# Batch boundaries of the edge sort's window fetches and moves, and the order of the last batches on the gpsimd queue

A Trainium2 kernel in raw Bass, reviewed for correctness before it was run.

## The reference

~~~python
import numpy as np
import jax
import jax.numpy as jnp
def _softmax(x, axis=-1):
    return jax.nn.softmax(x, axis=axis)
def _gelu(x):
    return jax.nn.gelu(x, approximate=True)
def _silu(x):
    return jax.nn.silu(x)
def _sigmoid(x):
    return jax.nn.sigmoid(x)
def _layernorm(x, axis=-1, eps=1e-05):
    m = jnp.mean(x, axis=axis, keepdims=True)
    v = jnp.var(x, axis=axis, keepdims=True)
    return (x - m) / jnp.sqrt(v + eps)
def _scatter_add(tgt, idx, src, axis=0):
    return tgt.at[idx].add(src)
def _segment_sum(src, seg, n):
    return jax.ops.segment_sum(src, seg, n)
kernel_name = 'mk_gps_d1_gnn_r8_b361db'
def setup_inputs(seed: int=0):
    np.random.seed(seed)
    _w = jnp.asarray
    def _rec_inputs():
        import jax
        import jax.numpy as jnp
        _gk = jax.random.key(seed)
        x = -0.0003713 + 1 * jax.random.normal(jax.random.fold_in(_gk, 1), (6250, 256), jnp.float32)
        src = jax.random.randint(jax.random.fold_in(_gk, 2), (100000,), 0, 6250, jnp.int32)
        dst = jax.random.randint(jax.random.fold_in(_gk, 3), (100000,), 0, 6250, jnp.int32)
        _o = jnp.argsort(dst, stable=True)
        src = src[_o]
        dst = dst[_o]
        edge_weight = -7.32377e-05 + 0.176746 * jax.random.normal(jax.random.fold_in(_gk, 12), (100000,), jnp.float32)
        return (x, src, dst, edge_weight)
    x, src, dst, edge_weight = _rec_inputs()
    def _L0_gnn_setup():
        import jax, jax.numpy as jnp
        import numpy as np
        N_NODES = 6250
        NNZ = 200000
        D_FEAT = 256
        key = jax.random.key(seed)
        k_x, k_v, k_r, k_c = jax.random.split(key, 4)
        x = jax.random.normal(k_x, (N_NODES, D_FEAT), dtype=jnp.float32)
        std = 1.0 / np.sqrt(NNZ / N_NODES)
        values = jax.random.normal(k_v, (NNZ,), dtype=jnp.float32) * std
        row = jax.random.randint(k_r, (NNZ,), 0, N_NODES, dtype=jnp.int64)
        col = jax.random.randint(k_c, (NNZ,), 0, N_NODES, dtype=jnp.int64)
        return {'x': x, 'values': values, 'row': row, 'col': col}
    _L0_gnn_all = _L0_gnn_setup()
    _L0_gnn_in = {k: v for k, v in _L0_gnn_all.items() if k in ()}
    del _L0_gnn_all
    def _L0_mix_setup():
        import jax, jax.numpy as jnp
        import numpy as np
        A, Bc, Cc = (0.5, 1.0, 1.0)
        H = 8
        EPS = 1e-12
        def _normalize(t):
            n = jnp.linalg.norm(t, axis=-1, keepdims=True)
            return t / jnp.maximum(n, EPS)
        key = jax.random.key(seed)
        ks = jax.random.split(key, 5)
        B, N, C = (8, 256, 256)
        D = C // H
        x = jax.random.normal(ks[0], (B, N, C), dtype=jnp.float32)
        Wqkv = jax.random.normal(ks[1], (3 * H * D, C), dtype=jnp.float32) * 0.02
        bqkv = jnp.zeros((3 * H * D,), dtype=jnp.float32)
        Wproj = jax.random.normal(ks[2], (C, H * D), dtype=jnp.float32) * 0.02
        bproj = jnp.zeros((C,), dtype=jnp.float32)
        temperature = jnp.ones((1, H, 1, 1), dtype=jnp.float32)
        return {'x': x, 'Wqkv': Wqkv, 'bqkv': bqkv, 'Wproj': Wproj, 'bproj': bproj, 'temperature': temperature}
    _L0_mix_all = _L0_mix_setup()
    _L0_mix_in = {k: v for k, v in _L0_mix_all.items() if k in ('Wqkv', 'bqkv', 'Wproj', 'bproj', 'temperature')}
    del _L0_mix_all
    def _L0_ffn_setup():
        import jax, jax.numpy as jnp
        import numpy as np
        B, S, H, F, E, K = (8, 512, 256, 512, 16, 2)
        EPS = 1e-05
        key = jax.random.key(seed)
        ks = jax.random.split(key, 9)
        sc = 0.02
        return {'x': jax.random.normal(ks[0], (B, S, H), dtype=jnp.float32), 'gate_w': jax.random.normal(ks[1], (H, E), dtype=jnp.float32) * sc, 'gate_b': jnp.zeros((E,), dtype=jnp.float32), 'w1': jax.random.normal(ks[2], (E, H, F), dtype=jnp.float32) * sc, 'b1': jnp.zeros((E, F), dtype=jnp.float32), 'w2': jax.random.normal(ks[3], (E, F, H), dtype=jnp.float32) * sc, 'b2': jnp.zeros((E, H), dtype=jnp.float32), 'gamma': jnp.ones((H,), dtype=jnp.float32), 'beta': jnp.zeros((H,), dtype=jnp.float32)}
    _L0_ffn_all = _L0_ffn_setup()
    _L0_ffn_in = {k: v for k, v in _L0_ffn_all.items() if k in ('gate_w', 'gate_b', 'w1', 'b1', 'w2', 'b2', 'gamma', 'beta')}
    del _L0_ffn_all
    return {'x': x, 'src': src, 'dst': dst, 'edge_weight': edge_weight, 'L0_mix_Wqkv': _L0_mix_in['Wqkv'], 'L0_mix_bqkv': _L0_mix_in['bqkv'], 'L0_mix_Wproj': _L0_mix_in['Wproj'], 'L0_mix_bproj': _L0_mix_in['bproj'], 'L0_mix_temperature': _L0_mix_in['temperature'], 'L0_ffn_gate_w': _L0_ffn_in['gate_w'], 'L0_ffn_gate_b': _L0_ffn_in['gate_b'], 'L0_ffn_w1': _L0_ffn_in['w1'], 'L0_ffn_b1': _L0_ffn_in['b1'], 'L0_ffn_w2': _L0_ffn_in['w2'], 'L0_ffn_b2': _L0_ffn_in['b2'], 'L0_ffn_gamma': _L0_ffn_in['gamma'], 'L0_ffn_beta': _L0_ffn_in['beta']}
def reference(x, src, dst, edge_weight, L0_mix_Wqkv, L0_mix_bqkv, L0_mix_Wproj, L0_mix_bproj, L0_mix_temperature, L0_ffn_gate_w, L0_ffn_gate_b, L0_ffn_w1, L0_ffn_b1, L0_ffn_w2, L0_ffn_b2, L0_ffn_gamma, L0_ffn_beta):
    import jax
    import jax.numpy as jnp
    def _L0_gnn_ref(x, values, row, col):
        import jax, jax.numpy as jnp
        import numpy as np
        N_NODES = 6250
        NNZ = 200000
        D_FEAT = 256
        msgs = values[:, None] * x[col]
        out = jax.ops.segment_sum(msgs, row, num_segments=N_NODES)
        return out
    def _L0_mix_ref(x, Wqkv, bqkv, Wproj, bproj, temperature):
        import jax, jax.numpy as jnp
        import numpy as np
        A, Bc, Cc = (0.5, 1.0, 1.0)
        H = 8
        EPS = 1e-12
        def _normalize(t):
            n = jnp.linalg.norm(t, axis=-1, keepdims=True)
            return t / jnp.maximum(n, EPS)
        B, N, C = x.shape
        D = C // H
        scale = float(D) ** 0.25
        qkv = (x @ Wqkv.T + bqkv).reshape(B, N, 3, H, D)
        qkv = jnp.transpose(qkv, (2, 0, 3, 1, 4))
        q, k, v = (qkv[0], qkv[1], qkv[2])
        q = q * scale
        v1 = jnp.concatenate([jnp.ones((B, H, N, 1), dtype=v.dtype), v], axis=-1)
        qn = _normalize(q) * (scale * temperature)
        kn = _normalize(k) * scale
        vN = v1 / N
        kv_mod = jnp.einsum('bhni,bhnj,bhne->bhije', kn, kn, vN)
        kv = jnp.einsum('bhnd,bhne->bhde', kn, vN)
        vsum = jnp.sum(vN, axis=-2)[:, :, None, :]
        y = A * jnp.einsum('bhni,bhnj,bhije->bhne', qn, qn, kv_mod) + scale ** 2 * Bc * jnp.einsum('bhnd,bhde->bhne', qn, kv) + scale ** 4 * Cc * vsum
        y_norm, y = (y[..., :1], y[..., 1:])
        y = y / y_norm
        out = jnp.transpose(y, (0, 2, 1, 3)).reshape(B, N, H * D)
        return out @ Wproj.T + bproj
    def _L0_ffn_ref(x, gate_w, gate_b, w1, b1, w2, b2, gamma, beta):
        import jax, jax.numpy as jnp
        import numpy as np
        B, S, H, F, E, K = (8, 512, 256, 512, 16, 2)
        EPS = 1e-05
        gate_logits = x @ gate_w + gate_b
        topk_vals, topk_idx = jax.lax.top_k(gate_logits, K)
        topk_w = jax.nn.softmax(topk_vals, axis=-1)
        h = jax.nn.relu(jnp.einsum('bsh,ehf->bsef', x, w1) + b1)
        expert_out = jnp.einsum('bsef,efh->bseh', h, w2) + b2
        sel = jnp.take_along_axis(expert_out, topk_idx[:, :, :, None], axis=2)
        moe = jnp.sum(topk_w[..., None] * sel, axis=2)
        y = x + moe
        mu = jnp.mean(y, axis=-1, keepdims=True)
        var = jnp.var(y, axis=-1, keepdims=True)
        return (y - mu) / jnp.sqrt(var + EPS) * gamma + beta
    xn = _layernorm(x, axis=-1)
    x = x + _L0_gnn_ref(xn, edge_weight, src, dst) + _L0_mix_ref(xn[None], L0_mix_Wqkv, L0_mix_bqkv, L0_mix_Wproj, L0_mix_bproj, L0_mix_temperature)[0]
    x = x + _L0_ffn_ref(_layernorm(x, axis=-1)[None], L0_ffn_gate_w, L0_ffn_gate_b, L0_ffn_w1, L0_ffn_b1, L0_ffn_w2, L0_ffn_b2, L0_ffn_gamma, L0_ffn_beta)[0]
    return x
_drawn_inputs = setup_inputs
def setup_inputs(seed=0):
    import zlib
    import numpy as np
    out = dict(_drawn_inputs(seed))
    spreads = {'L0_mix_bqkv': (0.0, 0.311),
     'L0_mix_bproj': (0.0, 0.1),
     'L0_mix_temperature': (1.0, 0.6),
     'L0_ffn_gate_b': (0.0, 0.1),
     'L0_ffn_b1': (0.0, 0.787),
     'L0_ffn_b2': (0.0, 0.1),
     'L0_ffn_gamma': (1.0, 0.2),
     'L0_ffn_beta': (0.0, 0.1)}
    factors = {'L0_mix_Wqkv': 27.416}
    for name, (base, spread) in spreads.items():
        noise = np.random.default_rng([zlib.crc32(name.encode()), seed]).standard_normal(out[name].shape)
        drawn = base * np.exp(spread * noise) if base else spread * noise
        out[name] = jnp.asarray(drawn.astype(out[name].dtype))
    for name, factor in factors.items():
        out[name] = (out[name] * factor).astype(out[name].dtype)
    return out
~~~

## The kernel before

This version passed the check below.

Parts that the change does not touch are left out, as marked.

~~~python
from contextlib import ExitStack
import concourse.bass as bass
from concourse import mybir
ALU = mybir.AluOpType
ACT = mybir.ActivationFunctionType
AX = mybir.AxisListType
F32 = mybir.dt.float32
I32 = mybir.dt.int32
BF16 = mybir.dt.bfloat16
U32 = mybir.dt.uint32
P = 128
N = 6250
E = 100000
C = 256
H, D = 8, 32
X = 16
F = 512
FC = F // P
NT = 50
NP = NT * P
EB = 8
GB = 12
NBK = 49
CT = 16
NCH = 49
ET = NCH * CT
assert ET * P >= E and NBK * P >= N
NB = 104
NRB = NB * EB // 64
assert NRB * 64 == NB * EB
DUMMY = 1024 * P
SPREAD = (N - P) // (P - 1)
assert SPREAD * (P - 1) + P - 1 < N
CW = CT * P + P
WID = NBK * CT
TG = 112
NTG = WID // TG
assert TG * NTG == WID and TG % CT == 0
BEND = [7, 14, 21, 28, 35, 42, 47, 49]
OHA = 6
CAP = (ET + 4) * P
LW = DUMMY + NBK * CAP
ROWS = 1 << 16
assert (DUMMY + NBK * CAP) // P < ROWS and NBK * ROWS + ROWS < 1 << 24 and DUMMY // P >= 2 * (NB * EB // 2) + 128
BIG = 16384
DW = 48
NK = NBK
QB = 4
NQB = (NK + QB - 1) // QB
SKIP = 3
KE = 4
KP = (NK - SKIP) * KE
EP = 416
assert EP % 2 == 0 and 2 * EP <= NB * EB and 2 * EP * P >= E + NBK * (P - 1)
TILES = -(-E // P)
OCTS, QUADS, PAIRED = (-(-(TILES - k * NBK) // (k + 1)) * (k + 1) // 2 for k in (7, 3, 1))
assert OCTS % 4 == 0 and (QUADS - OCTS) % 2 == 0
FINS = (4, 2, 2, 2)
QP = KP + sum(FINS)
PERS = (9, 9)
ENT = 4 * NBK
SCALE = float(D) ** 0.25
EPS_N = 1e-12
EPS_LN = 1e-5
U = 5
NU = NT // U
R = NP + P
ZW = C + 4
FT = 113
FTL = FT + 4
assert FT >= (2 * NK * P + X * (P - 1)) // P and FT % 4 == 1
ZR = X * R + 20 * P
def unit_tiles(u):
    return min(U, NK - u * U)
def width(b):
    return min(QB, NK - QB * b)
def batch_of(c):
    return sum(c >= end for end in BEND)
def first_edge(z):
    if z >= 2 * NQB:
        return EP
    if z >= 2 * (NQB - 1):
        left = EP - QP - sum(PERS) * (NQB - 1)
        return EP - left + (z % 2) * (left // 2)
    return QP + sum(PERS) * (z // 2) + PERS[0] * (z % 2)
GAPS = 7
def gap_edges(z):
    first, n = first_edge(z), first_edge(z + 1) - first_edge(z)
    cut = [first + -(-i * n // GAPS) for i in range(GAPS + 1)]
    return [range(cut[i], cut[i + 1]) for i in range(GAPS)]
def finish_edges(i):
    return range(KP + sum(FINS[:i]), KP + sum(FINS[:i + 1]))
def pair_order():
    order = [("edge", e) for e in range(QP)]
    for z in range(2 * NQB):
        for i, gap in enumerate(gap_edges(z)):
            if i < 2 and z and z % 2 == 0:
                order.append(("proj", QB * (z // 2 - 1) + 2 * i))
            order += [("edge", e) for e in gap]
    order.append(("proj", NK - 1))
    return {what: i for i, what in enumerate(order)}
ORDER = pair_order()
PAIRS = len(ORDER)
def unit_edges(e):
    n = 4 if e < OCTS else 2 if e < QUADS else 1
    first = e - (e - (0 if e < OCTS else OCTS)) % n
    return range(first, first + n)
def sums(what, i):
    if what == "proj":
        return min(2, NK - i)
    if i != unit_edges(i)[-1]:
        return 0
    return 1 if i < PAIRED else 2
ADDS = [0]
for each in ORDER:
    ADDS.append(ADDS[-1] + sums(*each))
def banks():
    side, need, held, last, unit = {}, {}, [0, 0], 1, None
    for p, (what, i) in enumerate(ORDER):
        if what == "edge" and i != unit_edges(i)[0]:
            side[what, i] = unit
        else:
            last = 1 - (last if unit is None else unit)
            side[what, i] = last
            need[what, i] = held[last]
        held[side[what, i]] = ADDS[p + 1]
        if what == "edge":
            unit = None if sums(what, i) else side[what, i]
    return side, need
SIDE, OPEN = banks()
def program(nc, x, srcT, dstT, wT, wqkvT, bqkv, wprojT, bproj, temp, gate_w, gate_b, w1, b1T, w2, b2,
            gamma, beta, out):
    with ExitStack() as ctx:
        def sb(name, shape, dt=F32):
            return ctx.enter_context(nc.sbuf_tensor(name, shape, dt))
        def sem(name):
            return ctx.enter_context(nc.semaphore(name))
        def sems(name, n):
            return [sem(f"{name}{i}") for i in range(n)]
        ds = bass.ds
        def window(t, offset, dims):
            a = t
            return bass.AP(tensor=a.tensor, offset=a.offset + offset, ap=[list(a.ap[0])] + dims)
        xn_dram = nc.dram_tensor("xn_dram", [NK * P, C], F32).ap()
        rec_dram = nc.dram_tensor("rec_dram", [2 * LW, 1], I32).ap()
        sort_dram = nc.dram_tensor("sort_dram", [NCH * 2 * CW, 1], I32).ap()
        z_dram = nc.dram_tensor("z_dram", [ZR, ZW], F32).ap()
        sum_dram = [nc.dram_tensor(f"sum_dram{k}", [NP + P, C], F32).ap() for k in range(2)]
        acc = sb("acc", [P, NT, C])
        ident = sb("ident", [P, P])
        upper = sb("upper", [P, P])
        ones = sb("ones", [P, P])
        eps = sb("eps", [P, 1])
        gw = sb("gw", [P, 2, X])
        gb_b = sb("gb_b", [P, X])
        b1c = sb("b1c", [P, X * FC])
        iota16 = sb("iota16", [P, X])
        base16 = sb("base16", [P, X])
        mv = sb("mv", [P, NT, 2])
        rstd = sb("rstd", [P, NT])
        nbias = sb("nbias", [P, NT])
        beta_b = sb("beta_b", [P, C])
        tokU = sb("tokU", [P, U])
        idcol = sb("idcol", [P, U])
        df = sb("df", [P, U])
        ew = sb("ew", [P, U])
        wlow = sb("wlow", [P, U])
        wsum = sb("wsum", [P, U])
        wmask = sb("wmask", [P, 1])
        wslot = [sb(f"wslot{k}", [P, 1]) for k in range(4)]
        idxy = [sb(f"idxy{k}", [P, 1], I32) for k in range(4)]
        crun = sb("crun", [P, X])
        st = sb("st", [P, U, 6])
        std5 = sb("std5", [P, U])
        big = sb("big", [P, 2 * X * 1024])
        used = [0]
        def part(shape, dt=F32):
            n = 1
            for k in shape[1:]:
                n *= k
            a = big[:, used[0]:used[0] + n]
            used[0] += n
            if dt != F32:
                a = a.bitcast(dt)
            if len(shape) == 3:
                a = a.rearrange("p (a b) -> p a b", a=shape[1])
            if len(shape) == 4:
                a = a.rearrange("p (a b c) -> p a b c", a=shape[1], b=shape[2])
            return a
# ... lines 190 to 216 left out
        KX = 1 + 2 * P
# ... lines 218 to 371 left out
        FTH = -(-FTL // 2)
# ... lines 373 to 386 left out
        bank = [ctx.enter_context(nc.psum_tensor(f"bank{k}", [P, 512], F32)) for k in range(4)]
        bqk = ctx.enter_context(nc.psum_tensor("bqk", [P, 1024], F32))
        b67 = ctx.enter_context(nc.psum_tensor("b67", [P, 1024], F32))
# ... lines 390 to 505 left out
        ZST = [16 * len(range(k, NU, 3)) for k in range(3)]
        ZSC = [sum(32 * unit_tiles(u) for u in range(k, NU, 3)) for k in range(3)]
# ... lines 508 to 534 left out
        NCONST = 30
        NFIRST = 21
        NCLOAD = 16 * 9
        block = ctx.enter_context(nc.Block())
        def load_group(u):
            return u if u < 2 else 1 + u // 2
        def unit_rows(table, u, n):
            return table[u * U * P:(u + 1) * U * P, :].rearrange("(p r) c -> p r c", r=U)[:, 0:n, :]
        @block.sync
        def _(sp):
# ... lines 545 to 554 left out
            sp.dma_start(rec_dram[LW:LW + DUMMY, :].rearrange("(p r) o -> p (r o)", p=P),
                         zero[:, 0:DUMMY // P].bitcast(I32)).then_inc(s_rz, 16)
            sp.dma_start(sort_dram.rearrange("(n r) o -> n (r o)", r=CW)[:, CT * P:CW], zero[0:2 * NCH, 0:P].bitcast(I32)
                         ).then_inc(s_rz, 16)
            sp.dma_start(beta_b[:], beta.partition_broadcast(P)).then_inc(s_gb, 16)
# ... lines 560 to 566 left out
            def store_xn(u):
                sp.wait_ge(s_xn, u + 1)
                n = min(U, NK - u * U)
                sp.dma_start(xn_dram[u * U * P:(u * U + n) * P, :].rearrange("(u p) c -> p u c", p=P),
                             rows[:, u * U:u * U + n, :]).then_inc(s_xnst, 16)
            for c in range(NCH):
                if c + 1 < NU // 2:
                    for k in range(2):
# ... lines 575 to 578 left out
                    store_xn(c - 2)
                if NU + 2 <= c < 2 * NU + 2:
                    a = U * (c - NU - 2)
                    sp.dma_start(sum_dram[1][a * P:(a + U) * P, :].rearrange("(p r) c -> p (r c)", p=P), zero).then_inc(s_zz, 16)
                if c == 2 * NU + 2:
                    for k in range(2):
                        sp.dma_start(sum_dram[k][NP:NP + P, :], zero[:, 0:C]).then_inc(s_zz, 16)
                    sp.dma_start(z_dram[X * R:, :].rearrange("(r p) c -> p r c", p=P),
                                 pad0.unsqueeze(1).broadcast_to([P, 20, ZW])).then_inc(s_pz, 16)
            def load_w(m, e):
                if m == 1:
                    sp.dma_start(w1s[:, e], w1[e].rearrange("(c p) f -> p c f", p=P)).then_inc(s_w, 16)
                else:
                    sp.dma_start(w2s[:, e], w2[e].rearrange("(c p) f -> p c f", p=P)).then_inc(s_w, 16)
            for e in range(4, X):
                sp.wait_ge(s_qT, 2 * (e - 3) + 2)
                load_w(2, e)
            sp.wait_ge(s_add, ADDS[PAIRS])
            pieces = [(1, e) for e in range(X)] + [(2, e) for e in range(4)]
            per = -(-len(pieces) // NU)
            for u in range(NU):
                for m, e in pieces[per * u:per * (u + 1)]:
                    load_w(m, e)
                n = unit_tiles(u)
                sp.wait_ge(s_z, u * U + n)
                sp.dma_start(unit_rows(sum_dram[0], u, n), zt5[u % 3][:, 0:n, 0:C]).then_inc(s_zst[u % 3], 16)
            sp.wait_ge(s_dz, 4)
            sp.wait_ge(s_tab, 1)
            for e in range(X // 2):
                row = sp.value_load(tailI[0:1, e:e + 1], min_val=0, max_val=X * R - P)
                sp.dma_start(z_dram[ds(row, P), :], padrow).then_inc(s_tail, 16)
            for k in range(3):
                sp.wait_ge(s_zsc[k], ZSC[k])
            sp.wait_ge(s_tail, 16 * X)
            sp.wait_ge(s_pz, 16)
            sp.wait_ge(s_tab, 2)
            def load_z(t, k):
                row = sp.value_load(rowI[0:1, ds(t, 1)], min_val=0, max_val=ZR - P)
                sp.dma_start(zt[k], z_dram[ds(row, P), :]).then_inc(s_ztin[k], 16)
            def load_b2(t, k):
                ex = sp.value_load(expI[0:1, ds(t, 1)], min_val=0, max_val=X - 1)
                sp.dma_start(b2t[k], bass.AP(tensor=b2.tensor, offset=b2.offset + ex * C, ap=[[0, P], [1, C]])).then_inc(s_b2in[k], 16)
            for k in range(2):
                load_z(k, k)
            load_b2(0, 0)
            with sp.Fori(0, FT // 4) as i:
                for k in range(4):
                    t = 4 * i + k
                    sp.wait_ge(f_zT, t + 1)
                    sp.wait_ge(f_meta, t + 1)
                    load_z(t + 2, k % 2)
                    sp.wait_ge(f_yo, t + 2)
                    load_b2(t + 1, (k + 1) % 2)
            for k in range(2):
                sp.wait_ge(s_ztin[k], 16 * (FT // 2 + 1))
                sp.wait_ge(s_b2in[k], 16 * (FT // 2 + 1 - k))
            for k in range(4):
                sp.wait_ge(s_ysc[k], 16 * len(range(k, FT, 4)))
            sp.wait_ge(f_w, FT + 2)
            for k in range(3):
                sp.wait_ge(s_zst[k], ZST[k])
            for u in range(NU):
                n = unit_tiles(u)
                for k, a in ((0, zc[u]), (1, z1[u])):
                    sp.dma_start(a[:, 0:n, :], unit_rows(sum_dram[k], u, n)).then_inc(s_zl[load_group(u)], 16)
                if u == 0:
                    sp.dma_start(gamma_b, gamma.partition_broadcast(P)).then_inc(s_gb, 16)
            for u in range(NU):
                sp.wait_ge(s_fo, u + 1)
                n = unit_tiles(u)
                sp.dma_start(out[u * U * P:(u * U + n) * P, :].rearrange("(u p) c -> p u c", p=P), zc[u][:, 0:n, :]).then_inc(s_ost, 16)
            sp.wait_ge(s_ost, 16 * NU)
        @block.gpsimd
        def _(pool):
            n = [0]
            def done(ins):
                n[0] += 1
                ins.then_inc(s_const, 1)
            def masked(t, pattern, op, base, cm, fill, also=None):
                pool.wait_ge(s_const, n[0])
                done(pool.affine_select(out=t, in_=t, pattern=pattern, compare_op=op, fill=fill, base=base,
                                        channel_multiplier=cm))
            done(pool.memset(eps[:], EPS_LN))
            done(pool.iota(tokU[:], [[1, U]], base=0, channel_multiplier=U, allow_small_or_imprecise_dtypes=True))
            pool.memset(zero, 0.0).then_inc(s_zero, 1)
            done(pool.memset(ident[:], 0.0))
            done(pool.memset(upper[:], 1.0))
            done(pool.memset(ones[:], 1.0))
            done(pool.memset(blk, 1.0))
            done(pool.memset(vmask, 1.0))
            done(pool.iota(iota16[:], [[1, X]], base=0, channel_multiplier=0, allow_small_or_imprecise_dtypes=True))
            done(pool.iota(base16[:], [[R, X]], base=0, channel_multiplier=0, allow_small_or_imprecise_dtypes=True))
            done(pool.iota(iotaP, [[1, P]], base=0, channel_multiplier=0, allow_small_or_imprecise_dtypes=True))
            done(pool.iota(iotaBf, [[1, NBK], [0, CT]], base=0, channel_multiplier=0, allow_small_or_imprecise_dtypes=True))
            done(pool.iota(pidx, [[0, 1]], base=0, channel_multiplier=1, allow_small_or_imprecise_dtypes=True))
            done(pool.iota(pidxI, [[0, 1]], base=0, channel_multiplier=1))
            done(pool.iota(colj, [[64, NRB]], base=0, channel_multiplier=1, allow_small_or_imprecise_dtypes=True))
            done(pool.memset(hi64, 0.0))
            done(pool.memset(triF, 1.0))
            done(pool.iota(iotaC, [[1, CT]], base=BIG // P, channel_multiplier=0, allow_small_or_imprecise_dtypes=True))
            done(pool.iota(bselI, [[-(TG // CT), NTG], [1, NBK]], base=0, channel_multiplier=0, allow_small_or_imprecise_dtypes=True))
            masked(ident[:], [[-1, P]], ALU.not_equal, 0, 1, 1.0)
            masked(upper[:], [[1, P]], ALU.is_gt, 0, -1, 0.0)
            masked(triF, [[1, TG]], ALU.is_gt, 0, -1, 0.0)
            assert n[0] == NFIRST
            masked(hi64, [[0, 1]], ALU.is_ge, 63, -1, 1.0)
            masked(blk, [[-D, 4], [0, D]], ALU.is_ge, 0, 1, 0.0)
            masked(blk, [[D, 4], [0, D]], ALU.is_ge, D - 1, -1, 0.0)
            masked(vmask, [[0, 1]], ALU.is_ge, N - 1 - (NK - 1) * P, -1, 0.0)
            done(pool.iota(selR, [[1, 16], [1, D]], base=1, channel_multiplier=0, allow_small_or_imprecise_dtypes=True))
            done(pool.iota(selI, [[0, 16], [1, D]], base=0, channel_multiplier=0, allow_small_or_imprecise_dtypes=True))
            done(pool.iota(spread.rearrange("p (g r) -> p g r", r=P), [[0, DUMMY // (P * P)], [SPREAD * P, P]], base=0, channel_multiplier=P))
            done(pool.memset(pad0, 0.0))
            pool.wait_ge(s_const, n[0])
            done(pool.iota(pad0[:, C:C + 1], [[0, 1]], base=NP, channel_multiplier=1, allow_small_or_imprecise_dtypes=True))
            assert n[0] == NCONST
            pool.wait_ge(s_csumS, 3)
            pool.tensor_tensor(wshift[:, 0:2 * C], wshift[:, 0:2 * C], bqkv_b, ALU.add).then_inc(s_shift, 1)
            pool.wait_ge(s_shift, 1)
            for c in range(2):
                pool.tensor_tensor(wqkv[:, c, :], wqkv[:, c, :], wshift, ALU.add).then_inc(s_wqkv, 1)
                pool.wait_ge(s_wqkv, c + 1)
            pool.wait_ge(s_rz, 48)
            pool.wait_ge(s_B, 1)
            pool.iota(tailz[0:64, :].bitcast(I32), [[SPREAD * P, P]], base=0, channel_multiplier=P).then_inc(s_tailm, 1)
            pool.memset(tailz[64:P, :], 0.0).then_inc(s_tailm, 1)
            pool.wait_ge(s_tailm, 2)
            def fetch_batch(m):
                k, end = m % 2, BEND[m]
                first = BEND[m - 1] if m else 0
                pool.wait_ge(s_idxs, m + 1)
                for c in range(first, end):
                    pool.wait_ge(s_sort[c % 2], 16 * (c // 2 + 1))
                    if m >= 2:
                        pool.wait_ge(s_scat, 16 * BEND[m - 2])
                    pool.indirect_dma_start(out=win[7 * k + c - first].bitcast(I32), out_offset=None, in_=sort_dram,
                                            in_offset=bass.IndirectOffsetOnAxis(ap=idxg[k][:, c - first:c - first + 1], axis=0)
                                            ).then_inc(s_win[c - first], 16)
            def move(c):
                m = batch_of(c)
                j = c - (BEND[m - 1] if m else 0)
                pool.wait_ge(s_win[j], 16 * (m + 1))
                if c:
                    pool.wait_ge(s_scat, 16 * c)
                pool.indirect_dma_start(out=rec_dram, in_=win[7 * (m % 2) + j].bitcast(I32), in_offset=None,
                                        out_offset=bass.IndirectOffsetOnAxis(ap=idxs[m % 2][:, j:j + 1], axis=0)
                                        ).then_inc(s_scat, 16)
            last = len(BEND) - 1
            for m in range(last):
                fetch_batch(m)
                for c in range(BEND[m - 1] if m else 0, BEND[m] - (2 if m == last - 1 else 0)):
                    move(c)
            fetch_batch(last)
            for c in range(BEND[last - 1] - 2, NCH):
                move(c)
            pool.wait_ge(s_idxt, 1)
            pool.wait_ge(s_scat, 16 * NCH)
            pool.indirect_dma_start(out=rec_dram, in_=tailz.bitcast(I32), in_offset=None,
                                    out_offset=bass.IndirectOffsetOnAxis(ap=idxt[:, 0:1], axis=0)
                                    ).then_inc(s_scat, 16)
            pool.wait_ge(s_idxr, 1)
            pool.wait_ge(s_scat, 16 * (NCH + 1))
            rec_rows = rec_dram.rearrange("(l r) o -> l (r o)", r=P)
            for g in range(NRB):
                pool.indirect_dma_start(out=rg[g].bitcast(I32), out_offset=None, in_=rec_rows,
                                        in_offset=bass.IndirectOffsetOnAxis(ap=idxr[:, g:g + 1], axis=0)
                                        ).then_inc(s_rg[g // 2], 16)
            pool.wait_ge(s_xnst, 16 * NU)
            for t in range(2 * EP):
                if t % 64 == 0:
                    pool.wait_ge(s_recs, t // 64 + 1)
                if t >= GB and t % 2 == 0:
                    pool.wait_ge(s_pair, ORDER["edge", (t - GB) // 2] + 1)
                pool.indirect_dma_start(out=gx[t % GB], out_offset=None, in_=xn_dram,
                                        in_offset=bass.IndirectOffsetOnAxis(ap=dstA[:, t:t + 1], axis=0)
                                        ).then_inc(s_gath[t // 2 % (GB // 2)], 16)
            def scatter_z(u, k):
                pool.wait_ge(s_idxz, u + 1)
                pool.sem_inc(s_here, 1)
                for j in range(unit_tiles(u)):
                    for m in range(2):
                        pool.indirect_dma_start(out=z_dram, in_=zt5[k][:, j, :], in_offset=None,
                                                out_offset=bass.IndirectOffsetOnAxis(ap=idxz[k][:, j, m:m + 1], axis=0)
                                                ).then_inc(s_zsc[k], 16)
            pool.wait_ge(s_gst, 1)
            pool.memset(padrow, 0.0).then_inc(s_dz, 1)
            pool.iota(thr, [[P, NT]], base=0, channel_multiplier=0, allow_small_or_imprecise_dtypes=True).then_inc(s_dz, 1)
            pool.iota(tau, [[1, FTL]], base=0, channel_multiplier=0, allow_small_or_imprecise_dtypes=True).then_inc(s_dz, 1)
            pool.wait_ge(s_dz, 3)
            pool.iota(padrow[:, C:C + 1], [[0, 1]], base=NP, channel_multiplier=1, allow_small_or_imprecise_dtypes=True).then_inc(s_dz, 1)
            for u in range(NU):
                scatter_z(u, u % 3)
            pool.wait_ge(s_gb, 16)
            for k in range(3):
                pool.wait_ge(s_zst[k], ZST[k])
            for t in range(FT):
                pool.wait_ge(f_ys, t + 1)
                if t >= 2:
                    pool.wait_ge(s_ysc[(t - 2) % 4], 16 * ((t - 2) // 4 + 1))
                pool.indirect_dma_start(out=sum_dram[t % 2], in_=yo[t % 4], in_offset=None,
                                        out_offset=bass.IndirectOffsetOnAxis(ap=idxy[t % 4][:, 0:1], axis=0),
                                        compute_op=ALU.add).then_inc(s_ysc[t % 4], 16)
                if 4 <= t < 4 + NK:
                    mine = acc[:, t - 4, :]
                    pool.tensor_tensor(mine, mine, beta_b[:], ALU.add).then_inc(s_xb, 1)
            pool.wait_ge(s_gb, 32)
            for u in range(NU):
                pool.wait_ge(s_fn, u + 1)
                n = unit_tiles(u)
                pool.tensor_tensor(zc[u][:, 0:n, :], zc[u][:, 0:n, :], gamma_b.unsqueeze(1).broadcast_to([P, n, C]), ALU.mult).then_inc(s_gm, 1)
        @block.scalar
        def _(act):
            act.dma_start(wqkv, wqkvT.rearrange("(c p) n -> p c n", p=P)).then_inc(s_cload, 16)
            act.dma_start(wproj, wprojT.rearrange("(c p) n -> p c n", p=P)).then_inc(s_cload, 16)
            act.dma_start(bqkv_b, bqkv[0:2 * C].partition_broadcast(P)).then_inc(s_cload, 16)
            act.dma_start(bvT, bqkv[2 * C:3 * C].rearrange("(c p) -> p c", p=P), allow_slow_non_contiguous=True).then_inc(s_cload, 16)
            act.dma_start(bproj_b, bproj.partition_broadcast(P)).then_inc(s_cload, 16)
            act.dma_start(temp_b, temp.partition_broadcast(P)).then_inc(s_cload, 16)
            act.dma_start(gb_b[:], gate_b.partition_broadcast(P)).then_inc(s_cload, 16)
            act.dma_start(gw[:], gate_w.rearrange("(c p) n -> p c n", p=P)).then_inc(s_cload, 16)
            act.dma_start(b1c[:], b1T).then_inc(s_cload, 16)
            act.sem_inc(f_zTe, 2)
            act.sem_inc(f_hTe, 2)
            act.wait_ge(s_const, 1)
            def answer(q, out_, in_, func, **kw):
                act.wait_ge(s_ask, q + 1)
                act.activation(out_, in_, func, **kw).then_inc(s_act, 1)
            NORM_ASKS = 2 * NU
            def unit_root(u, q):
                answer(q, std5[:], mv[:, ds(u * U, U), 1:2].rearrange("p u o -> p (u o)"), ACT.Sqrt, bias=eps[:])
            def norm_rows(u):
                act.wait_ge(s_ask, 2 * u + 2)
                for j in range(min(U, NK - u * U)):
                    t = u * U + j
                    row = rows[:, ds(t, 1), :].rearrange("p o c -> p (o c)")
                    a = act.activation(row, acc[:, ds(t, 1), :].rearrange("p o c -> p (o c)"), ACT.Identity, scale=rstd[:, ds(t, 1)], bias=nbias[:, ds(t, 1)])
                a.then_inc(s_xn, 1)
            act.wait_ge(s_const, NCONST)
            def sort_totals(c):
                act.wait_ge(s_tt, c + 1)
                if c >= 2:
                    act.wait_ge(s_tot, c - 1)
                act.activation(ttS[c % 2][0:TG, 0:NTG], ps_tt, ACT.Copy).then_inc(s_ttS, 1)
            def sort_table(c):
                m = batch_of(c)
                act.wait_ge(s_tot, c + 1)
                if m >= 2:
                    act.wait_ge(s_idxs, m - 1)
                act.activation(ntab[m % 2][:, c - (BEND[m - 1] if m else 0), :], ps_tot, ACT.Copy).then_inc(s_totS, 1)
            def sort_perm(c):
                act.wait_ge(s_perm, c + 1)
                if c >= 2:
                    act.wait_ge(s_fold, c - 1)
                act.activation(perm4[c % 2], ps_perm, ACT.Copy).then_inc(s_perm4, 1)
            def sort_fold(c):
                act.wait_ge(s_fold, c + 1)
                if c >= 2:
                    act.wait_ge(s_sort[c % 2], 16 * (c // 2))
                act.activation(permC[c % 2][0:32, :], ps_fold, ACT.Copy).then_inc(s_foldS, 1)
            def sort_slots(c):
                act.wait_ge(s_pk, c + 1)
                if c >= 2:
                    act.wait_ge(s_perm, c - 1)
                for t in range(OHA):
                    act.activation(ohs[c % 2][:, t, :], iotaP, ACT.Square, scale=-1.0, bias=pkF[c % 2][:, 1, t:t + 1]
                                   ).then_inc(s_oha0, 1)
                act.wait_ge(s_oha0, OHA * (c + 1))
                mine = ohs[c % 2][:, 0:OHA, :]
                act.activation(mine, mine, ACT.Relu, scale=-1.0, bias=ones[:, 0:1]).then_inc(s_oha, 1)
            sort_totals(0)
            sort_table(0)
            for i, (lo, hi) in enumerate(((0, 512), (512, 3 * C))):
                act.wait_ge(s_csum, i + 1)
                act.activation(wshift[:, lo:hi], ps_csum[:, 0:hi - lo], ACT.Copy, scale=-1.0 / C).then_inc(s_csumS, 1)
            act.activation(bqkv_b, bqkv_b, ACT.Copy, scale=1.0 / C).then_inc(s_csumS, 1)
            for c in range(NCH):
                if c:
                    sort_perm(c - 1)
                if c < NCH - 1:
                    sort_totals(c + 1)
                sort_slots(c)
                if c < NCH - 1:
                    sort_table(c + 1)
                if c:
                    sort_fold(c - 1)
                if c < NU:
                    unit_root(c, 2 * c)
                if 0 < c <= NU:
                    norm_rows(c - 1)
            sort_perm(NCH - 1)
            sort_fold(NCH - 1)
            def offsets(q):
                if 4 * q < 2 * EP:
                    if 4 * q >= 2 * EB:
                        act.wait_ge(s_pair, ORDER["edge", 2 * q - EB + 1] + 1)
                    act.wait_ge(s_recs, NRB)
                    for t in range(4 * q, 4 * q + 4):
                        act.activation(wd[t % (2 * EB)], iotaP, ACT.Square, scale=-1.0, bias=locA[:, t:t + 1]).then_inc(s_off, 1)
            def evac_xT(s, k):
                act.wait_ge(s_xTp, s + 1)
                act.activation(xT[k], ps_xT.rearrange("p (c n) -> p c n", c=2), ACT.Identity, bias=ones[:, 0:1]).then_inc(s_xT, 1)
            def key_turn(s):
                k = s % 2
                if s >= SKIP:
# ... lines 883 to 1039 left out
        def _(v):
# ... lines 1041 to 1050 left out
            def link(ins):
                mark(ins)
                join()
            def loop(first, last, body):
                start = base[0] + n[0]
                per = body_steps[body]
                with v.Fori(first, last) as i:
                    base[0], n[0] = start + (i - first) * per, 0
                    body(i, False)
                    assert n[0] == per, n[0]
                base[0], n[0] = start + (last - first) * per, 0
            def flat(a):
                return a.rearrange("p o c -> p (o c)")
# ... lines 1064 to 1097 left out
            def places(m):
                k = m % 2
                first = BEND[m - 1] if m else 0
                w = BEND[m] - first
                v.wait_ge(s_totS, BEND[m])
                if m:
                    at = mark(v.tensor_copy(brun[:, 0, :], brun[:, BEND[m - 1] - (BEND[m - 2] if m > 1 else 0), :]))
                    need(at)
                N_ = ntab[k][:, 0:w, 0:NBK]
                S_ = ntab[k][:, 0:w, NBK:2 * NBK]
# ... lines 1108 to 1145 left out
                if m >= 2:
                    v.wait_ge(s_scat, 16 * BEND[m - 2])
                at = mark(v.scalar_tensor_tensor(out=idxg[k][:, 0:w], in0=offs[:, 0, 0:w], scalar=float(first * 2 * CW),
                                                 in1=gbase[:, 0:w], op0=ALU.add, op1=ALU.add))
# ... lines 1150 to 1152 left out
            def sort_chunk(c):
# ... lines 1154 to 1156 left out
                v.tensor_reduce(rawI, ps_rank[k].rearrange("p (b t) -> p t b", t=CT), AX.X, ALU.max).then_inc(s_pos, 1)
                if c + 2 < NCH:
                    count(c + 2)
                v.wait_ge(s_pos, c + 1)
# ... lines 1161 to 1178 left out
                m = batch_of(c)
                if c + 1 == BEND[m]:
                    places(m)
                join()
# ... lines 1183 to 1236 left out
            def sort_finish():
                last = brun[:, BEND[-1] - BEND[-2], :]
                mark(v.scalar_tensor_tensor(out=jsel, in0=iotaP[:, 0:NBK], scalar=colp, in1=last, op0=ALU.is_equal, op1=ALU.mult, accum_out=off))
                link(v.tensor_tensor(fsel, last, bbase, ALU.subtract))
                v.tensor_tensor(idxt[:], off, tailw, ALU.add).then_inc(s_idxt, 1)
                classes = [slice(NBK * i, NBK * (i + 1)) for i in range(4)]
# ... lines 1243 to 1259 left out
                mark(v.tensor_scalar(fbeg[:, ENT - 1:ENT], frow[:, ENT - 1:ENT], -float(NBK * ROWS), None, ALU.add))
                v.wait_ge(s_perm, NCH)
                join()
                for g in range(NRB):
# ... lines 1264 to 1502 left out
            def combine_front(u):
                n = unit_tiles(u)
                v.wait_ge(s_zl[load_group(u)], 32 if u < 2 else 64)
                link(v.tensor_tensor(zc[u][:, 0:n, :], zc[u][:, 0:n, :], z1[u][:, 0:n, :], ALU.add))
                row_stats(lambda j: zc[u][:, j, :], u, n)
# ... lines 1508 to 1518 left out
            sort_setup()
            for c in range(NCH):
                sort_chunk(c)
                if c == 0:
# ... lines 1523 to 1625 left out
        def _(pe):
# ... lines 1627 to 1666 left out
            def fold(c):
                pe.wait_ge(s_perm4, c + 1)
                if c:
                    pe.wait_ge(s_foldS, c)
                else:
                    pe.wait_ge(s_bpe, 1)
                pe.matmul(ps_fold, fold4, perm4[c % 2], start=True, stop=True).then_inc(s_fold, 1)
# ... lines 1674 to 1685 left out
            pe.wait_ge(s_csumS, 2)
            for c in range(NCH):
                if c < NCH - 1:
                    totals(c + 1)
                    rank(c + 1)
                if c:
                    fold(c - 1)
                permute(c)
            fold(NCH - 1)
            def turn_records():
                for g in range(NRB):
# ... lines 1697 to 1700 left out
            def edge(e):
# ... lines 1702 to 1705 left out
                for j in range(2):
# ... lines 1707 to 1711 left out
                    if e < PAIRED:
                        a = pe.matmul(to[:, 0:C], wd[t % (2 * EB)], gx[t % GB], start=(e == unit[0] and j == 0),
                                      stop=(e == unit[-1] and j == 1), skip_group_check=True)
                    else:
                        a = pe.matmul(to[:, C * j:C * (j + 1)], wd[t % (2 * EB)], gx[t % GB], start=True, stop=True, skip_group_check=True)
                a.then_inc(s_pair, 1)
# ... lines 1718 to 1729 left out
            def moments(s, part_):
# ... lines 1731 to 1735 left out
                if part_ < 2:
                    for j in range(4):
                        h = 4 * part_ + j
                        pe.matmul(bank[part_][D * j:D * (j + 1), :], vb[k][:, D * h:D * (h + 1)],
                                  kk[k][:, h].rearrange("p s i -> p (s i)"), start=(s == 0), stop=(s == NK - 1),
                                  skip_group_check=True)
                else:
                    for c in range(2):
                        pe.matmul(bank[2 + c][:, 0:KX], vb[k][:, P * c:P * (c + 1)], kx[k][:, c, :], start=(s == 0), stop=False,
# ... lines 1745 to 1781 left out
            pe.wait_ge(s_xn, NU)
            pe.wait_ge(s_pos, NCH)
            turn_xn(0)
            project_in(0)
# ... lines 1786 to 1966 left out
def kernel(x, src, dst, edge_weight, L0_mix_Wqkv, L0_mix_bqkv, L0_mix_Wproj, L0_mix_bproj, L0_mix_temperature,
# ... lines 1968 to 1989 left out
    args = [nc.dram_tensor(k, a.shape, mybir.dt.from_np(a.dtype), kind="ExternalInput").ap() for k, a in arrays.items()]
    args.append(nc.dram_tensor("y_out", (NK * P, C), F32, kind="ExternalOutput").ap())
# ... lines 1992 to 1995 left out
~~~

## The change

The 49 sorted chunks are placed, fetched and moved in batches, and `BEND` lists where each batch ends. The change tapers the tail into batches of 4, 2 and 1 chunks instead of 5 and 2. Most of the late moves can then be issued before the final chunk is placed, and little work remains after it. The last fetch is issued one move early, so its latency hides behind the move of chunk 47.

~~~diff
--- before.py
+++ after.py
@@ -35,9 +35,9 @@
 WID = NBK * CT
 TG = 112
 NTG = WID // TG
 assert TG * NTG == WID and TG % CT == 0
-BEND = [7, 14, 21, 28, 35, 42, 47, 49]
+BEND = [7, 14, 21, 28, 35, 42, 46, 48, 49]
 OHA = 6
 CAP = (ET + 4) * P
 LW = DUMMY + NBK * CAP
 ROWS = 1 << 16
@@ -725,12 +725,12 @@
                                         ).then_inc(s_scat, 16)
             last = len(BEND) - 1
             for m in range(last):
                 fetch_batch(m)
-                for c in range(BEND[m - 1] if m else 0, BEND[m] - (2 if m == last - 1 else 0)):
+                for c in range(BEND[m - 1] if m else 0, BEND[m] - (1 if m == last - 1 else 0)):
                     move(c)
             fetch_batch(last)
-            for c in range(BEND[last - 1] - 2, NCH):
+            for c in range(BEND[last - 1] - 1, NCH):
                 move(c)
             pool.wait_ge(s_idxt, 1)
             pool.wait_ge(s_scat, 16 * NCH)
             pool.indirect_dma_start(out=rec_dram, in_=tailz.bitcast(I32), in_offset=None,
~~~

## The check

The check is the build for the chip, then a run in the instruction-level simulator with its race detector on. The run must end, and the outputs must be finite and agree with the reference within bounds. The ways it can end:

A. it passes
B. a data race: two accesses to the same memory (SBUF, PSUM or DRAM) that nothing orders, a PSUM bank conflict among them
C. a semaphore race: a wait that different increments can meet, or an increment or clear that is not ordered with a wait and can change what the wait sees
D. deadlock or hang: instructions wait on each other for ever, whether the build finds the cycle, the simulator stops, or the run times out
E. NaN or inf turns up in an output or on the way
F. wrong values: finite, but they differ from the reference by more than the check allows
G. a read of memory that was never written or still holds another tile's data, or an access out of bounds
H. the build refuses the kernel: no space, an operand or instruction that the hardware rules do not allow, or a check of the builder such as low-precision accumulation
I. the chip stops the program with an error

## The review, before the run

The new batches are m=0..5 with seven chunks each, m=6 = 42–45, m=7 = 46–47 and m=8 = 48. There are now nine batches, so the last batch has even parity and width 1.

**`s_win` counts.** `move` waits `s_win[j] >= 16*(m+1)`. That requires slot j to have been fetched in every earlier batch, so widths must not grow. They run 7×6, 4, 2, 1.
- Slot 0 gets 9 increments and move(48) waits for 144.
- Slot 1 gets 8 increments and move(47) waits for 128.
- Slots 2 and 3 get 7 increments and moves 44 and 45 wait for 112.

**Two fetches in flight on one `s_win`.** The early last fetch could cause this. For m=7 the loop runs `range(46, 48 - 1)`, which is move(46). That move has already waited for `s_win[0]` at 128 before fetch 48 increments it. Only fetch 47 can be outstanding then, on `s_win[1]`. The second loop, `range(BEND[last - 1] - 1, NCH)`, gives 47 and 48. Every chunk moves once and in order, and `s_scat >= 16 * c` serialises the moves.

**`win` reuse.** Fetch 48 writes `win[0]`, last used by chunk 42. `pool.wait_ge(s_scat, 16 * BEND[m - 2])` requires 736, meaning moves 0–45 are complete. Move(46) has been issued by then, so the wait can be met. Pending move(47) reads `win[8]`.

**`idxg` and `idxs` reuse.** `places(8)` overwrites parity 0, which fetches and moves 42–45 read. The vector's wait on `s_scat` at 736 covers those moves, and each move followed its own `s_win` wait. Move(47) reads parity 1, which is not written again.

**`ntab`.** `sort_table(48)` writes parity 0 after `s_idxs >= 7`, so after `places(6)`. `sort_table(46)` waits for 6. Slot numbers stay within 0–6.

**Deadlock.**
- `places(8)` needs the scatter of chunk 45. That needs `places(6)`, run at chunk 45, and chunk 45's store.
- The store follows scalar's `sort_fold(45)` in its iteration 46, which needs `s_pk >= 47`. The vector produces that in chunk 46, before it can block at chunk 48.
- `places(8)` also waits `s_totS >= 49`, supplied by `sort_table(48)` in scalar iteration 47. On `s_idxs`, that call needs only 7.
- Gpsimd, waiting for `s_idxs >= 8` in `fetch_batch(7)`, has already issued moves 42–45. `places(7)` needs only 16*42 on `s_scat`. No cycle appears.
- Fetch 48 waits for `s_idxs >= 9` while move(47) is still unissued, but `places(8)` needs moves only through 45.

**`brun` carry.** `BEND[m-1] - BEND[m-2]` selects row 4 for m=7 and row 2 for m=8, the width of the preceding batch. `sort_finish` reads row `BEND[-1] - BEND[-2]` = 1, the total after the width-1 batch. `places` now runs in adjacent chunks 47 and 48, with the vector's `join()` between them and alternating `ntab`/`idxg`/`idxs`.

**Indices and numerics.** The scalar `first * 2 * CW` is at most 48*4352 = 208,896, exact in fp32. Fetch and move order per chunk is unchanged, so overlapping window tails are still overwritten in the same order. The final tail scatter waits for `16 * NCH` as before.

**Least trust.** The middle of `places` is not shown, and it now runs with w=1, where the earlier minimum was 2. A slice such as `1:w` would be empty and could be refused. A literal 8 for the number of batches, or memory reuse that assumes the last batch has odd parity, could also hide in code not shown. The visible lines use `0:w`, `BEND`, `batch_of` and `len(BEND)` throughout, which argues against all of these.

Chances: A 0.80, B 0.05, C 0.02, D 0.04, E 0.01, F 0.03, G 0.01, H 0.04, I 0.00.

Forecast: A

## The result

The version passed the check. It also gave the right result on a Trainium2 chip.

## An earlier try

An earlier version of this change failed with a semaphore race:

~~~text
SemaphoreRace: Pool (I-1209) waits for semaphore $124 s_win0 >= 128, which can be met by Pool (I-1196) (incremented it to 128) and also by Pool (I-1207) (incremented it to 144): on hardware the wait may pass after either.
~~~

From that version to this one:

~~~diff
--- before.py
+++ after.py
@@ -720,22 +720,22 @@
                 pool.wait_ge(s_win[j], 16 * (m + 1))
                 if c:
                     pool.wait_ge(s_scat, 16 * c)
                 pool.indirect_dma_start(out=rec_dram, in_=win[7 * (m % 2) + j].bitcast(I32), in_offset=None,
                                         out_offset=bass.IndirectOffsetOnAxis(ap=idxs[m % 2][:, j:j + 1], axis=0)
                                         ).then_inc(s_scat, 16)
             last = len(BEND) - 1
             for m in range(last):
                 fetch_batch(m)
-                for c in range(BEND[m - 1] if m else 0, BEND[m] - (2 if m == last - 1 else 0)):
+                for c in range(BEND[m - 1] if m else 0, BEND[m] - (1 if m == last - 1 else 0)):
                     move(c)
             fetch_batch(last)
-            for c in range(BEND[last - 1] - 2, NCH):
+            for c in range(BEND[last - 1] - 1, NCH):
                 move(c)
             pool.wait_ge(s_idxt, 1)
             pool.wait_ge(s_scat, 16 * NCH)
             pool.indirect_dma_start(out=rec_dram, in_=tailz.bitcast(I32), in_offset=None,
                                     out_offset=bass.IndirectOffsetOnAxis(ap=idxt[:, 0:1], axis=0)
                                     ).then_inc(s_scat, 16)
             pool.wait_ge(s_idxr, 1)
             pool.wait_ge(s_scat, 16 * (NCH + 1))
             rec_rows = rec_dram.rearrange("(l r) o -> l (r o)", r=P)
~~~

## Which parts matter

Each of these was run through the same check:

- the change without its part at lines 39 to 39 (from `BEND = [7, 14, 21, 28, 35, 42, 47, 49]`) of the kernel before: passed the check
- the change without its part at lines 729 to 732 (from `for c in range(BEND[m - 1] if m else 0, BEND[m] - (2 if m == last - 1 `) of the kernel before: failed with a semaphore race ("SemaphoreRace: Pool (I-1209) waits for semaphore $124 s_win0 >= 128, which can be met by Pool (I-1196) (incremented it to 128) and also by Pool (I-1207) (incremented it to 144): on hardware the wait may pass after either.")

## Why

The riskiest place is the early last fetch on the gpsimd queue, because each `s_win` semaphore is shared by every batch that uses its slot. `fetch_batch` adds 16 to `s_win[c - first]`. `move` waits `pool.wait_ge(s_win[j], 16 * (m + 1))`, which is exact only if no later fetch on slot j can add its 16 before that wait.

With `BEND` ending in 42, 46, 48, 49, slot 0 is used by every batch. Its eighth increment (to 128) is the fetch of chunk 46, and its ninth (to 144) is the fetch of chunk 48. On `s_win[0]`, only move(46) waits for 128.

In the passing version the loop for m=7 is `range(46, 48 - 1)`, so gpsimd executes move(46) and its wait for 128 before `fetch_batch(last)`. The increment to 144 is therefore issued after that wait. The only move held back is 47, which waits on `s_win[1]` for 128, and batch 8 never touches that slot.

The slip that breaks it is leaving the literal at 2. Then m=7 gives `range(46, 46)`, which is empty, and the code order becomes fetch 46, fetch 47, fetch 48, move(46). Move(46) then waits for 128 with both slot-0 increments possibly in flight.

The run without the part at lines 729 to 732 fails with exactly this message: `s_win0 >= 128` can be met by the increment to 128 and by the one to 144. The earlier try failed with the same message.

The memory was not the issue there, since chunk 46 lands in `win[7]` and chunk 48 in `win[0]`. The count no longer named one DMA. The Trainium skill's page "DMA: Bandwidth & Descriptors" describes this: with two DMAs in flight on one semaphore, early engine completions of the second can fill the count before the first has landed.

The literal 2 was safe with the old `BEND`. Its last batch used slots 0 and 1, and the held moves 45 and 46 sat on slots 3 and 4. With the old `BEND` and the literal 1, only move 46 on slot 4 is held, and that run passed too. For these `s_win` waits the condition is that the slots of the held moves and the slots of the next batch do not overlap.

Other places that hold:
- **`win[0]` reuse.** Fetch 48 follows `pool.wait_ge(s_scat, 16 * BEND[m - 2])`, which is 736, so moves 0 to 45 have finished. Chunk 42 was the last earlier user.
- **`idxg` and `idxs` reuse.** For m=8 the vector engine waits for the same 736. Move(47), still pending, reads the other parity.
- **No cycle.** Gpsimd holds move(47) back while it waits in `fetch_batch(last)` for `s_idxs` at 9. The vector's `places(8)` needs moves only through 45, all issued earlier in gpsimd code order.
- **Batch count.** `last = len(BEND) - 1`, `batch_of` and `BEND[-1] - BEND[-2]` follow the new list. That the unshown lines accept nine batches and a width of 1 is shown by the passing run, not by visible code.

The runs do not settle whether the new split is faster, since no timings are shown. What the rejected version would compute on a chip is not run.

## On a chip

The version gave the right result on a Trainium2 chip, so here the simulator's pass was borne out. A right chip result alone would not clear a race on a shared semaphore, because how two DMAs' increments interleave is a matter of timing; that rests on the DMA page named above, while the ordering that removes the race in this version rests on the code.

## The review in hindsight

The forecast was right. The deciding step was "Two fetches in flight on one `s_win`". The step before it had counted slot 0's increments; this one saw that move(46) had waited for 128 before fetch 48 increments `s_win[0]`, and concluded that only fetch 47 could be outstanding, on `s_win[1]`. That is the exact hazard on which the earlier try failed, closed by the program order of the passing version.

The counts for slots 0 to 3, which the short batches use, were worked out with real numbers, and the `win`, `idxg` and `idxs` reuse was tied to the wait at 736.

One step was left undone. The review proved the literal 1 safe for this `BEND` but did not state the general condition, that held moves and the next batch must use disjoint slots. Computing `BEND[m] - 2` once for m=7 would have shown that the new `BEND` needs the new literal; the run with the old `BEND` and the literal 1 shows that the reverse does not hold. The doubts about unshown lines, such as the width-1 case in `places`, were fairly marked and are closed by the run.

## What to carry to other kernels

When a prefetch is moved ahead of pending consumers, list the semaphore each pending consumer waits on and the semaphores the prefetch increments, and check that the two sets are disjoint, or that each shared semaphore has one transfer in flight at a time or its wait takes the total of the transfers in flight. A hard-coded number of held-back steps is tied to the batch widths, so changing the batch table means recomputing it. Separate destination buffers do not help if the completion count is shared and a wait takes less than the total of the transfers in flight: keep one transfer in flight per semaphore, or place the wait before the next increment is issued.
